# A change to a kernel

A Trainium2 kernel in raw Bass. Each change is traced through the code before it is run; then its result is given, and at the end why.

## The inputs

The reference program's inputs, by name, type and shape:

~~~text
L0_attn_x: float32 [2, 4096, 256]
L0_attn_weight_qkv: float32 [256, 768]
L0_attn_out_w: float32 [256, 256]
L0_attn_out_b: float32 [256]
L0_ffn_w1: float32 [1024, 256]
L0_ffn_b1: float32 [1024]
L0_ffn_w2: float32 [256, 1024]
L0_ffn_b2: float32 [256]
L1_attn_ln_gamma: float32 [256]
L1_attn_ln_beta: float32 [256]
L1_attn_W_up: float32 [256, 256]
L1_attn_b_up: float32 [256]
L1_attn_conv_w: float32 [128, 1, 3]
L1_attn_conv_b: float32 [128]
L1_attn_W_delta: float32 [128, 128]
L1_attn_b_delta: float32 [128]
L1_attn_W_B: float32 [128, 64]
L1_attn_W_C: float32 [128, 64]
L1_attn_A_log: float32 [128, 64]
L1_attn_D: float32 [128]
L1_attn_W_down: float32 [128, 256]
L1_attn_b_down: float32 [256]
L1_ffn_gate_w: float32 [16, 256]
L1_ffn_Wg: float32 [16, 512, 256]
L1_ffn_Wu: float32 [16, 512, 256]
L1_ffn_Wd: float32 [16, 256, 512]
L1_ffn_Ws_g: float32 [512, 256]
L1_ffn_Ws_u: float32 [512, 256]
L1_ffn_Ws_d: float32 [256, 512]
~~~

## The kernel

This version passes the check below. Parts that the changes do not touch are left out, as marked.

~~~python
from contextlib import ExitStack
import concourse.bass as bass
from concourse import mybir
F32 = mybir.dt.float32
F32R = mybir.dt.float32r
F16 = mybir.dt.float16
I32 = mybir.dt.int32
U32 = mybir.dt.uint32
ALU = mybir.AluOpType
ACT = mybir.ActivationFunctionType
AX_X = mybir.AxisListType.X
P = 128
BATCH = 2
SEQ = 4096
TOKENS = BATCH * SEQ
D = 256
DC = D // P
GROUP = 512
GT = GROUP // P
GROUPS = SEQ // GROUP
# ... lines 21 to 25 left out
        self.engine, self.passed, self.base = engine, {}, {}
# ... lines 27 to 32 left out
class Stage:
    def __init__(self, nc, ctx, sems, name):
        self.nc, self.ctx, self.sems, self.name = nc, ctx, sems, name
    def sb(self, name, shape, dtype=F32):
        return self.ctx.enter_context(self.nc.sbuf_tensor(f"{name}_sb", shape, dtype))
    def ring(self, name, n, shape, dtype=F32):
        return [self.sb(f"{name}{i}", shape, dtype) for i in range(n)]
    def ps(self, name, shape):
        return self.ctx.enter_context(self.nc.psum_tensor(name, shape, F32))
    def sem(self, name):
        return self.sems.enter_context(self.nc.semaphore(f"{self.name}_{name}"))
    def sem_ring(self, name, n):
        return [self.sem(f"{name}{i}") for i in range(n)]
# ... lines 46 to 76 left out
class Constants(Stage):
    def __init__(self, nc, ctx, sems):
        super().__init__(nc, ctx, sems, "consts")
# ... lines 80 to 91 left out
class Fence:
    def __init__(self, nc, sems):
        self.sem = sems.enter_context(nc.semaphore("stage_end"))
# ... lines 95 to 102 left out
class LayerNorm(Stage):
    def __init__(self, nc, ctx, sems, name):
        super().__init__(nc, ctx, sems, name)
# ... lines 106 to 136 left out
class KeysValues(Stage):
    def __init__(self, nc, ctx, sems):
        super().__init__(nc, ctx, sems, "kv")
# ... lines 140 to 159 left out
class Layer0Weights(Stage):
    def __init__(self, nc, ctx, sems, a):
        super().__init__(nc, ctx, sems, "w0")
# ... lines 163 to 182 left out
    def raw_room(self, room, ffn):
        self.raw_w1T = room.sb("w1T_raw", [P, DC, self.hidden])
        self.raw_w2T = room.sb("w2T_raw", [P, self.hb, D])
        self.raw_qkv = room.sb("qkv_raw", [P, 3 * DC, D])
        self.raw_wo = room.sb("wo_raw", [P, DC, D])
        self.low = room.sb("low_band", [P, 3 * DC, P], F16)
# ... lines 189 to 282 left out
class Ffn0(Stage):
    def __init__(self, nc, ctx, sems):
        super().__init__(nc, ctx, sems, "ffn")
# ... lines 286 to 288 left out
        self.xt_hi = self.ring("xt_hi_b", 2, [P, GROUP], F32R)
        self.xt_lo = self.ring("xt_lo_b", 2, [P, GROUP], F32R)
        self.xt_16 = self.ring("xt_16_b", 2, [P, GROUP], F16)
        self.x_16 = self.sb("x_16_b", [P, GT, P], F16)
        self.g_out = self.ring("g_out_b", G_BUFFERS, [P, GT, D])
        self.h_hi = self.ring("h_hi_b", SLOTS, [P, GROUP], F32R)
        self.h_lo = self.ring("h_lo_b", SLOTS, [P, GROUP], F32R)
        self.ln = LayerNorm(nc, ctx, sems, "ln0")
        self.s_x = self.sem_ring("x_landed", X_BUFFERS)
# ... lines 298 to 313 left out
def ffn0_order(b, hidden, out, load, after, begin):
    first = b * GROUPS
    for n in range(-GROUP_LEAD, ALL_HID + GATES_AT + 1):
# ... lines 317 to 320 left out
        for g in range(GROUPS):
            if 0 <= n - 8 * g + GROUP_LEAD < GROUP_LEAD:
                load(first + g, n - 8 * g + GROUP_LEAD)
# ... lines 324 to 327 left out
def ffn0_sync(e, w, k, wt, a, b, g_dram):
    x_dram = a["x"]
    def load(G, s):
        if s == 0:
            w.wait_ge(k.s_turned, 2 * (G - X_BUFFERS + 1))
            w.wait_ge(k.s_kv, KEEPS * (G - X_BUFFERS + 1))
            e.dma_start(k.x[G % X_BUFFERS][:, :, :], x_dram[G * GROUP:(G + 1) * GROUP, :].rearrange("(j p) d -> p j d", p=P)).then_inc(k.s_x[G % X_BUFFERS], 16)
    def save(G):
        w.wait_ge(k.s_gate, G + 1)
        e.dma_start(g_dram[G * GROUP:(G + 1) * GROUP, :].rearrange("(j p) d -> p j d", p=P),
# ... lines 338 to 342 left out
    ffn0_order(b, nothing, nothing, load, after, lambda n: weights0_sync(e, w, wt, a, n))
def ffn0_landings(k, b):
    n = (b + 1) * GROUPS
    return [(sem, 16 * len(range(i, n, X_BUFFERS))) for i, sem in enumerate(k.s_x)] + [
        (sem, 16 * n // G_BUFFERS) for sem in k.s_g_saved]
def ffn0_vector(e, w, k, wt, kv, b):
    def statistics(G, half):
        x = k.x[G % X_BUFFERS]
        w.wait_ge(k.s_x[G % X_BUFFERS], 16 * (G // X_BUFFERS + 1))
# ... lines 352 to 362 left out
    def load(G, s):
        first, half = part(LN_STATS_AT, s), part(LN_APPLY_AT, s)
        if first is not None:
            statistics(G, first)
        if half is not None:
            apply(G, half)
        if s == TURN0_AT + 2:
            w.wait_ge(k.s_xt_16, G + 1)
            w.wait_ge(k.s_xt_hi, 2 * G + 1)
            w.wait_ge(k.s_hid, 8 * (G - 1))
            e.tensor_tensor(k.xt_lo[G % 2][:, :], k.turn_bank[:, :], f32(k.xt_hi[G % 2][:, :]), ALU.subtract).then_inc(k.s_xt_lo, 1)
        if s == TURN1_AT + 2:
            cols = slice(G % GROUPS * GROUP, (G % GROUPS + 1) * GROUP)
            w.wait_ge(k.s_xt_hi, 2 * G + 2)
            e.tensor_tensor(kv.k_lo[:, cols], k.turn_bank[:, :], f32(kv.k_hi[:, cols]), ALU.subtract).then_inc(k.s_xt_lo, 1)
# ... lines 378 to 396 left out
    ffn0_order(b, hidden, nothing, load, after, lambda n: weights0_vector(e, w, wt, k, n))
def ffn0_gpsimd(e, w, k, wt, kv, consts, b):
# ... lines 399 to 410 left out
    def load(G, s):
        if s == LN_RSTD_AT:
            norm_rstd_gpsimd(e, w, k.ln, consts, GT, G)
        if s == KEEP_AT:
            keep(G)
        if s == TURN0_AT + 2:
            cols = slice(G % GROUPS * GROUP, (G % GROUPS + 1) * GROUP)
            w.wait_ge(k.s_xt_16, G + 1)
            e.tensor_scalar(kv.k16[:, cols], k.xt_16[G % 2][:, :], 1.0, 0.0, ALU.mult, ALU.add).then_inc(k.s_kv, 1)
# ... lines 420 to 425 left out
    ffn0_order(b, nothing, nothing, load, after, nothing)
def ffn0_tensor(e, w, k, wt, kv, consts, b):
    def load(G, s):
        if s not in (TURN0_AT, TURN1_AT):
            return
        c, x = (TURN0_AT, TURN1_AT).index(s), k.x[G % X_BUFFERS]
        w.wait_ge(k.ln.s_normed, GT * (G + 1))
        w.wait_ge(k.s_xt_lo, 2 * G + c)
        w.wait_ge(consts.ready, CONSTS_READY)
        for j in range(GT):
            turned = e.transpose(k.turn_bank[:, j * P:(j + 1) * P], x[:, j, c * P:(c + 1) * P], consts.identity[:, :])
        turned.then_inc(k.s_turned, 1)
    def hidden(H):
        G, f = divmod(H, 8)
        g = G % GROUPS
        cols = slice(g * GROUP, (g + 1) * GROUP)
# ... lines 442 to 466 left out
    ffn0_order(b, hidden, out, load, nothing, lambda n: weights0_tensor(e, w, wt, consts, k, n))
def ffn0_scalar(e, w, k, wt, kv, b):
    def load(G, s):
        if s == TURN0_AT + 1:
            w.wait_ge(k.s_turned, 2 * G + 1)
            w.wait_ge(k.s_kv, KEEPS * (G - 1))
            e.activation(k.xt_16[G % 2][:, :], k.turn_bank[:, :], ACT.Copy).then_inc(k.s_xt_16, 1)
            w.wait_ge(k.s_hid, 8 * (G - 1))
            e.activation(k.xt_hi[G % 2][:, :], k.turn_bank[:, :], ACT.Copy).then_inc(k.s_xt_hi, 1)
        if s == TURN1_AT + 1:
            g = G % GROUPS
            w.wait_ge(k.s_turned, 2 * G + 2)
            e.activation(kv.k_hi[:, g * GROUP:(g + 1) * GROUP], k.turn_bank[:, :], ACT.Copy).then_inc(k.s_xt_hi, 1)
# ... lines 480 to 501 left out
    ffn0_order(b, hidden, nothing, load, after, lambda n: weights0_scalar(e, w, wt, n))
# ... lines 503 to 505 left out
TILES = SEQ // P
STEPS = TILES * KEY_CHUNKS
class Attention(Stage):
    def __init__(self, nc, ctx, sems):
        super().__init__(nc, ctx, sems, "attn")
# ... lines 511 to 514 left out
        self.q_hi = self.ring("q_hi_b", 2, [P, DC, GROUP], F32R)
        self.q_lo = self.ring("q_lo_b", 2, [P, DC, GROUP], F32R)
# ... lines 517 to 526 left out
        self.ln = LayerNorm(nc, ctx, sems, "ln1")
# ... lines 528 to 530 left out
        self.s_scored = self.sem("scored")
        self.s_chunk_max = self.sem("chunk_max")
        self.s_max = self.sem("max")
        self.s_exp = self.sem("exp")
        self.s_corr = self.sem("corr")
        self.s_turned = self.sem("turned")
        self.s_pt_hi = self.sem("pt_hi")
        self.s_pt_lo = self.sem("pt_lo")
        self.s_pv = self.sem("pv")
        self.s_scaled = self.sem("acc_scaled")
        self.s_acc = self.sem("acc")
        self.s_sum = self.sem("sum")
        self.s_recip = self.sem("recip")
        self.s_y = self.sem("y")
        self.s_y_turned = self.sem("y_turned")
        self.s_yt_hi = self.sem("yt_hi")
        self.s_yt_lo = self.sem("yt_lo")
        self.s_out = self.sem("out")
        self.s_biased = self.sem("biased")
        self.s_gated = self.sem("gated")
        self.s_x1 = self.sem("x1")
        self.s_x = self.sem_ring("x_moved", 2)
        self.s_g = self.sem_ring("g_landed", 2)
        self.s_xn = self.sem("xn_saved")
        self.w_raw = self.ring("split_raw", 2, [P, 1024])
        self.w_hi = self.ring("split_hi", 2, [P, 1024], F32R)
        self.w_lo = self.ring("split_lo", 2, [P, 1024], F32R)
        self.s_w_raw = self.sem_ring("split_raw_landed", 2)
        self.s_split = self.sem("split")
        self.s_w_saved = self.sem_ring("split_saved", 2)
        self.outputs, self.q_asked = 0, 0
EXPERTS = 16
WEIGHTS = 3 * (EXPERTS + 1)
def raw_weight(a, r):
    expert, kind = divmod(r, 3)
    name = ("WgT", "WuT", "WdT")[kind]
    ap = a[name][expert] if expert < EXPERTS else a[("Ws_gT", "Ws_uT", "Ws_dT")[kind]]
    return ap.rearrange("(c p) n -> p c n", p=P)
def attention_order(b, scores, running_max, exponentials, turn, values, accumulate, queries, residual):
    first, last = b * STEPS, (b + 1) * STEPS - 1
    for band in range(DC):
        queries(b * GROUPS, band)
    scores(first, 0)
    scores(first, 1)
    running_max(first)
    exponentials(first)
    pending = None
    for i in range(first, last + 1):
        t, c = divmod(i, KEY_CHUNKS)
        if t % TILES + GT < TILES:
            if c == KEY_CHUNKS - 1 and t % GT == GT - 2:
                queries(t // GT + 1, 0)
            elif c == 0 and t % GT == GT - 1:
                queries(t // GT + 1, 1)
        if i < last:
            scores(i + 1, 0)
        turn(i, 0)
        if i < last:
            scores(i + 1, 1)
        turn(i, 1)
        if i < last:
            running_max(i + 1)
            exponentials(i + 1)
        values(i, 0)
        if pending is not None:
            next(pending, None)
        values(i, 1)
        accumulate(i)
        if c == KEY_CHUNKS - 1:
            if pending is not None:
                finish(pending)
            pending = residual(t)
# ... lines 603 to 609 stand in the diff
        view = raw_weight(a, r)
        e.dma_start(k.w_raw[r % 2][:, :].rearrange("p (c n) -> p c n", c=view.shape[1]), view).then_inc(k.s_w_raw[r % 2], 16)
    def split_save(r):
        w.wait_ge(k.s_split, 4 * (r + 1))
        e.dma_start(w_dram[0][r], f32(k.w_hi[r % 2][:, :])).then_inc(k.s_w_saved[r % 2], 16)
        e.dma_start(w_dram[1][r], f32(k.w_lo[r % 2][:, :])).then_inc(k.s_w_saved[r % 2], 16)
    def residual(t):
        if t % TILES and t <= WEIGHTS:
            split_save(t - 1)
        if t < WEIGHTS:
            split_load(t)
        rows = slice(t * P, (t + 1) * P)
        x, s_x, n = k.x[t % 2], k.s_x[t % 2], t // 2
        w.wait_ge(s_x, 32 * n)
        w.wait_ge(k.ln.s_normed, t - 1)
        e.dma_start(x[:, :], x_dram[rows, :]).then_inc(s_x, 16)
        w.wait_ge(k.s_gated, t - 1)
        e.dma_start(k.g[t % 2][:, :], g_dram[rows, :]).then_inc(k.s_g[t % 2], 16)
        yield
        yield
        w.wait_ge(k.s_x1, t + 1)
        e.dma_start(x1_dram[rows, :], x[:, :]).then_inc(s_x, 16)
# ... lines 632 to 637 stand in the diff
def attention_landings(k, b):
    n = (b + 1) * TILES
    saved = min(n, WEIGHTS)
    return [(k.s_x[0], 16 * n), (k.s_x[1], 16 * n), (k.s_g[0], 16 * n // 2),
            (k.s_g[1], 16 * n // 2), (k.s_xn, 16 * n)] + [
        (sem, 32 * len(range(i, saved, 2))) for i, sem in enumerate(k.s_w_saved)]
def attention_vector(e, w, k, wt, b):
    def queries(G, band):
        w.wait_ge(k.s_q_hi, DC * G + band + 1)
        w.wait_ge(k.s_scored, 8 * GT * (G - 1))
        e.tensor_tensor(k.q_lo[G % 2][:, band, :], k.misc[:, :], f32(k.q_hi[G % 2][:, band, :]), ALU.subtract).then_inc(k.s_q_lo, 1)
    def running_max(i):
        t, c = divmod(i, KEY_CHUNKS)
        v = k.cols[t % 2]
        w.wait_ge(k.s_scored, 2 * (i + 1))
        if c == 0:
            w.wait_ge(k.s_y, t - 1)
        e.tensor_reduce(v[:, 0, c:c + 1], k.scores[i % 2][:, :], AX_X, ALU.max, negate=True).then_inc(k.s_chunk_max, 1)
        w.wait_ge(k.s_chunk_max, i + 1)
        if c == 0:
            e.tensor_copy(v[:, 1, 0:1], v[:, 0, 0:1]).then_inc(k.s_max, 1)
        else:
            w.wait_ge(k.s_max, i)
            e.tensor_tensor(v[:, 1, c:c + 1], v[:, 1, c - 1:c], v[:, 0, c:c + 1], ALU.min).then_inc(k.s_max, 1)
    def turn(i, half):
        n = 2 * i + half
        w.wait_ge(k.s_pt_hi, n + 1)
        w.wait_ge(k.s_pv, n - 1)
        e.tensor_tensor(k.pt_lo[n % 2][:, :], k.pt[n % 2][:, :], f32(k.pt_hi[n % 2][:, :]), ALU.subtract).then_inc(k.s_pt_lo, 1)
    def accumulate(i):
        t, c = divmod(i, KEY_CHUNKS)
        v, acc = k.cols[t % 2], k.acc[t % 2]
        w.wait_ge(k.s_pv, 2 * (i + 1))
        if c == 0:
            w.wait_ge(k.s_x1, t - 1)
            e.tensor_copy(acc[:, :], k.y_bank[:, 0:D]).then_inc(k.s_scaled, 1)
            w.wait_ge(k.s_exp, i + 1)
            e.tensor_copy(v[:, 4, 0:1], v[:, 3, 0:1]).then_inc(k.s_sum, 1)
        else:
            w.wait_ge(k.s_corr, (KEY_CHUNKS - 1) * t + c)
            w.wait_ge(k.s_acc, i)
            e.scalar_tensor_tensor(acc[:, :], acc[:, :], v[:, 2, c:c + 1], k.y_bank[:, 0:D], ALU.mult, ALU.add).then_inc(k.s_scaled, 1)
            w.wait_ge(k.s_exp, i + 1)
            w.wait_ge(k.s_sum, i)
            e.scalar_tensor_tensor(v[:, 4, c:c + 1], v[:, 4, c - 1:c], v[:, 2, c:c + 1], v[:, 3, c:c + 1],
                                   ALU.mult, ALU.add).then_inc(k.s_sum, 1)
        w.wait_ge(k.s_scaled, i + 1)
        e.tensor_tensor(acc[:, P:D], acc[:, P:D], k.y_bank[:, D:D + P], ALU.add).then_inc(k.s_acc, 1)
    def residual(t):
        v, acc, x = k.cols[t % 2], k.acc[t % 2], k.x[t % 2]
        w.wait_ge(k.s_sum, KEY_CHUNKS * (t + 1))
        e.reciprocal(v[:, 0, KEY_CHUNKS:KEY_CHUNKS + 1], v[:, 4, KEY_CHUNKS - 1:KEY_CHUNKS]).then_inc(k.s_recip, 1)
        w.wait_ge(k.s_recip, t + 1)
        w.wait_ge(k.s_acc, KEY_CHUNKS * (t + 1))
        e.tensor_scalar(acc[:, :], acc[:, :], v[:, 0, KEY_CHUNKS:KEY_CHUNKS + 1], None, ALU.mult).then_inc(k.s_y, 1)
        yield
        w.wait_ge(k.s_yt_hi, t + 1)
        w.wait_ge(k.s_out, t)
        e.tensor_tensor(k.yt_lo[:, :, :], k.misc[:, 0:D].rearrange("p (c q) -> p c q", c=DC), f32(k.yt_hi[:, :, :]),
                        ALU.subtract).then_inc(k.s_yt_lo, 1)
        yield
        w.wait_ge(k.s_out, t + 1)
        e.tensor_tensor(acc[:, :], k.misc[:, D:2 * D], wt.out_b[:, :], ALU.add).then_inc(k.s_biased, 1)
        yield
        w.wait_ge(k.s_x1, t + 1)
        norm_statistics_vector(e, w, k.ln, [x[:, :]], t)
        w.wait_ge(k.s_xn, 16 * t)
        norm_apply_vector(e, w, k.ln, [x[:, :]], [k.xn[:, :]], t)
    attention_order(b, nothing, running_max, nothing, turn, nothing, accumulate, queries, residual)
def attention_gpsimd(e, w, k, consts, b):
    def split(r, half):
        raw, hi, lo = (t[r % 2][:, half * BANK:(half + 1) * BANK] for t in (k.w_raw, k.w_hi, k.w_lo))
# ... lines 710 to 714 left out
    def residual(t):
# ... lines 716 to 724 left out
        w.wait_ge(k.s_x[t % 2], 32 * n + 16)
# ... lines 726 to 729 left out
def attention_tensor(e, w, k, wt, kv, consts, b):
# ... lines 731 to 744 left out
    def queries(G, band):
        tokens = slice((G % GROUPS) * GROUP, (G % GROUPS + 1) * GROUP)
# ... lines 747 to 826 left out
ALL_CHUNKS = BATCH * CHUNKS
# ... lines 828 to 835 left out
class ScanWeights(Stage):
    def __init__(self, nc, ctx, sems):
        super().__init__(nc, ctx, sems, "w1")
# ... lines 839 to 923 left out
class Fills(Stage):
    def __init__(self, nc, ctx, sems, n):
        super().__init__(nc, ctx, sems, "fills")
# ... lines 927 to 975 left out
class Scan(Stage):
    def __init__(self, nc, ctx, sems, y_bank, decay_banks, c_bank):
        super().__init__(nc, ctx, sems, "scan")
# ... lines 979 to 1000 left out
        self.ln = LayerNorm(nc, ctx, sems, "ln_scan")
# ... lines 1002 to 1087 left out
def scan_sync(e, w, k, fills, wt, a, xn_dram, s_dram, b_dram):
    def prepare(c):
        for s in range(PREPARE_STEPS):
            if s == 0:
                if c > 0:
                    fills.wait_filled(w, "turned", c - 1, DC - 1)
                e.dma_start(k.xn[:, :, :], xn_dram[c * CHUNK:(c + 1) * CHUNK, :].rearrange("(j p) d -> p j d", p=P)).then_inc(k.s_xn, 16)
# ... lines 1095 to 1103 left out
    def load_residual(c):
        for pair in range(GT // 2):
            w.wait_ge(k.s_out[pair], 32 * c)
            e.dma_start(k.out[pair][:, :, :], rows(xn_dram, c, pair)).then_inc(k.s_out[pair], 16)
# ... lines 1108 to 1461 left out
                c_upper(c)
            yield from no_steps(after_part(c, s))
    def decay(S):
        c, n = divmod(S, STATES)
        w.wait_ge(k.s_delta, c + 1)
        w.wait_ge(k.s_scan, S - DECAY_BANKS + 1)
        e.activation(k.decay_banks[S % DECAY_BANKS][:, :], k.delta[c % 2][:, :], ACT.Exp, scale=wt.a[:, n:n + 1]).then_inc(k.s_decay, 1)
    def keep(i):
        m = i % PAIRS
        w.wait_ge(k.s_scan, PAIR * (i + 1))
        e.activation(k.state[:, m * PAIR:(m + 1) * PAIR], k.h[i % H_BUFFERS][:, :, CHUNK - 1], ACT.Copy).then_inc(k.s_kept, 1)
    def gated_upper(c):
        w.wait_ge(k.s_gated, c + 1)
        fills.wait_filled(w, "bc", min(c + 1, ALL_CHUNKS - 1), 1)
        if c > 0:
            fills.wait_filled(w, "down", c - 1, 1)
        e.activation(k.u_hi[:, :], X, ACT.Copy).then_inc(k.s_g_hi, 1)
    def y_out(c):
        w.wait_ge(k.s_y, STATES * (c + 1))
        w.wait_ge(k.s_delta, min(c + 2, ALL_CHUNKS))
        w.wait_ge(k.s_g_lo, c)
        e.activation(X, k.y_bank[:, :], ACT.Copy).then_inc(k.s_y_out, 1)
    def down(c):
        for s in range(DOWN_STEPS):
            if s == 0:
                y_out(c)
            if s == GATED_AT + 1:
                gated_upper(c)
            yield
    yield from scan_order(prepare, nothing, nothing, nothing, nothing, nothing, decay, nothing, nothing, keep, down)
CAPACITY = 2 * SEQ // EXPERTS
LISTS = BATCH * EXPERTS
SLOT_TILES = CAPACITY // P
HIDDEN = 512
HB = HIDDEN // P
ROWS16, COLS32 = 16, 32
SCORE_BITS = 30
BITS_RATE = 1.0
LISTS_RATE = 1.3
SHARED_RATE = 1.0
MOE_RATE = 1.0
ALL_GROUPS = TOKENS // GROUP
BLOCKS_OF = (DC, DC, HB)
BLOCKS = ALL_GROUPS + LISTS
PICK_BITS = 3
PICK_TIES = PICK_BITS + 2 * SCORE_BITS
PICK_RANKS = PICK_TIES + 3
PICK_SLOTS = PICK_RANKS + 9
PICK_LISTS = PICK_SLOTS + 5
QUARTERS = 4
QUARTER = SEQ // QUARTERS
TURNS = QUARTER // P
SIGN_SUM = 2 * CAPACITY - 1 - SEQ
NEXT_FLOAT = 1.25 * 2.0 ** -24
TIES_STEP = 1 + SCORE_BITS
BACK_STEP = TIES_STEP + 4
LISTS_STEP = BACK_STEP + 1
TURN_AT = (7, 8)
LOGITS_AT = 13
GATE_AT = (17, 18, 19, 20)
UP_AT = (29, 31, 33, 35)
DOWN_AT = (40, 41, 43, 44)
FETCH_AT = (0, 4, 19)
BLOCK_STEPS = 19
BLOCK_LENGTH = 48
def pipeline(blocks, step):
    for t in range(BLOCK_STEPS * (len(blocks) - 1) + BLOCK_LENGTH):
        for n, q in enumerate(blocks):
            if 0 <= t - BLOCK_STEPS * n < BLOCK_LENGTH:
                step(q, t - BLOCK_STEPS * n)
        yield
# ... lines 1533 to 1542 stand in the diff
        self.weight = self.sb("moe_weight", [P, LISTS * SLOT_TILES])
        with ExitStack() as blocks:
            room = Stage(nc, blocks, sems, "blocks")
            self.xt_hi = room.ring("moe_xt_hi", 2, [P, DC, CAPACITY], F32R)
            self.xt_lo = room.ring("moe_xt_lo", 2, [P, DC, CAPACITY], F32R)
            self.h_hi = room.sb("moe_h_hi", [P, HB, CAPACITY], F32R)
            self.h_lo = room.sb("moe_h_lo", [P, HB, CAPACITY], F32R)
            with ExitStack() as tmp:
                room = Stage(nc, tmp, sems, "chosen")
                self.scores = room.sb("moe_scores", [P, LISTS, SEQ // P])
                with ExitStack() as inner:
                    self.shared_room(Stage(nc, inner, sems, "shared"))
                with ExitStack() as inner:
                    self.choose_room(Stage(nc, inner, sems, "choose"))
            with ExitStack() as tmp:
                room = Stage(nc, tmp, sems, "experts")
                self.w_hi = room.ring("expert_hi", 4, [P, 1024], F32R)
                self.w_lo = room.ring("expert_lo", 4, [P, 1024], F32R)
        self.s_x = self.sem_ring("x_landed", 2)
        self.s_gather = self.sem_ring("gathered", 2)
        self.s_saved = self.sem_ring("saved", 2)
        self.s_scatter = self.sem_ring("scattered", 2)
        self.s_ws = self.sem_ring("shared_w_landed", 3)
        self.s_w = self.sem_ring("w_landed", 4)
        self.s_gate_raw = self.sem("gate_raw_landed")
        self.s_gate_w = self.sem("gate_w")
        self.s_xt_hi = self.sem("xt_hi")
        self.s_gate_max = self.sem("gate_max")
        self.s_gate_recip = self.sem("gate_recip")
        self.s_scores = self.sem("scores")
        self.s_gelu = self.sem("gelu")
        self.s_h_hi = self.sem("h_hi")
        self.s_h_lo = self.sem("h_lo")
        self.s_made = self.sem("made")
        self.s_pick = self.sem("pick")
        self.s_signs = self.sem("signs")
# ... lines 1579 to 1584 stand in the diff
        self.gate_lo = room.sb("gate_lo", [P, DC, EXPERTS], F32R)
        self.logits = room.ring("logits", 2, [P, GT, EXPERTS])
        self.small = room.ring("softmax_small", 2, [P, 2, GT])
        self.ws_hi = room.ring("shared_hi", 3, [P, 1024], F32R)
        self.ws_lo = room.ring("shared_lo", 3, [P, 1024], F32R)
    def choose_room(self, room):
        full = [P, LISTS, TILES]
        self.group, self.below = room.sb("group", [P, P]), room.sb("below", [P, P])
        self.lists = room.sb("lists", full)
        self.bits, self.trial, self.step = (room.sb(name, [P, 1], I32) for name in ("bits", "trial", "step"))
        self.count, self.need, self.tie, self.value = (room.sb(name, [P, 1]) for name in ("count", "need", "tie", "value"))
        self.room, self.offset = room.sb("room", [P, 1]), room.sb("offset", [P, 1])
        self.above, self.equal, self.rank, self.tmp = (room.sb(name, full) for name in ("above", "equal", "rank", "tmp"))
        self.row_i, self.iota_i = room.sb("row_i", [P, BATCH * TILES], I32), room.sb("iota_i", [P, COLS32], I32)
        self.row_f, self.iota_f = room.sb("row_f", [P, BATCH * TILES]), room.sb("iota_f", [P, COLS32])
        self.left = room.ring("onehot_left", 2, [P, TILES, 2 * ROWS16])
    def right(self, l):
        return self.x[l % 2][:, :, :].rearrange("p a b -> p (a b)").rearrange("p (t c) -> p t c", c=COLS32)
    def ws(self, kind):
        return [t[kind][:, :].rearrange("p (c n) -> p c n", c=BLOCKS_OF[kind]) for t in (self.ws_hi, self.ws_lo)]
    def expert_w(self, r):
        return [t[r % 4][:, :].rearrange("p (c n) -> p c n", c=BLOCKS_OF[r % 3]) for t in (self.w_hi, self.w_lo)]
def moe_order(pace, prepare, shared, choose, experts, last):
    yield from prepare
    yield from pipeline(range(ALL_GROUPS), shared)
    pace.rate = BITS_RATE
    for step, _ in enumerate(choose):
        if step == BACK_STEP:
            pace.rate = LISTS_RATE
        yield
    pace.rate = MOE_RATE
    yield from pipeline(range(ALL_GROUPS, BLOCKS), experts)
    yield from last
def prepare_steps():
    yield from no_steps(3)
CHOOSE_STEPS = LISTS_STEP + 2 * (LISTS + 1) + 1
def flat(t):
# ... lines 1622 to 1627 stand in the diff
            fills.wait_filled(w, "moe_turned", q - 2, DC - 1)
# ... lines 1629 to 1635 stand in the diff
            yield
    def keep(q, pair):
        fills.wait_emptied(w, "moe_down", q, 2 * pair)
        fills.wait_emptied(w, "moe_down", q, 2 * pair + 1)
        rows = acc_dram[q * GROUP + pair * 2 * P:q * GROUP + (pair + 1) * 2 * P, :]
        e.dma_start(rows.rearrange("(j p) d -> p j d", p=P), k.out[pair][:, :, :]).then_inc(k.s_saved[pair], 16)
    def shared(q, s):
        if s == 0 and q > 0:
            load(q)
        pair = part((DOWN_AT[1] + 2, DOWN_AT[3] + 2), s)
        if pair is not None:
            keep(q, pair)
    def choose():
        yield from no_steps(CHOOSE_STEPS - 1)
        wait_lists(w, fills)
        for kind in range(2):
            e.dma_start(list_dram[kind].rearrange("l (a c) -> a l c", a=ROWS16),
                        k.lists[kind * ROWS16:(kind + 1) * ROWS16, :, :]).then_inc(k.s_lists, 16)
        w.wait_ge(k.s_lists, 32)
        slots = lambda kind: list_dram[kind].rearrange("l (p j) -> p l j", p=P)
        as_lists = lambda ap: ap.rearrange("p (l j) -> p l j", j=SLOT_TILES)
        e.dma_start(as_lists(k.tmp[:, 0:SLOT_TILES, :].rearrange("p a b -> p (a b)")), slots(0)).then_inc(k.s_back, 16)
        e.dma_start(as_lists(k.weight[:, :]), slots(1)).then_inc(k.s_back, 16)
        yield
    def fetch(r):
        if r == 0:
            w.wait_ge(k.s_pick, PICK_LISTS + 2 * LISTS + 1)
            wait_lists(w, fills)
            w.wait_ge(k.s_hot, 2 * LISTS)
        wait_expert_slot(w, fills, r)
        for half, slot in enumerate((k.w_hi[r % 4], k.w_lo[r % 4])):
            e.dma_start(f32(slot[:, :]), w_dram[half][r]).then_inc(k.s_w[r % 4], 16)
    def routed(q, s):
        expert, b = divmod(q - ALL_GROUPS, BATCH)
        kind = part(FETCH_AT, s)
        if b == 0 and kind is not None:
            fetch(3 * expert + kind)
    yield from moe_order(pace, prepare(), shared, choose(), routed, last)
def moe_landings(k):
    each = 16 * ALL_GROUPS
    return [(k.s_x[0], each // 2), (k.s_x[1], each // 2), (k.s_saved[0], each), (k.s_saved[1], each),
            (k.s_gather[0], 64 * LISTS // 2), (k.s_gather[1], 64 * LISTS // 2), (k.s_scatter[0], 32 * LISTS),
            (k.s_scatter[1], 32 * LISTS), (k.s_gate_raw, 16), (k.s_lists, 32), (k.s_back, 32)] + [
        (sem, 32) for sem in k.s_ws] + [(sem, 32 * 3 * EXPERTS // 4) for sem in k.s_w]
def wait_gate(w, fills, q):
    for f in (HB - 2, HB - 1):
        fills.wait_filled(w, "moe_gate", q, f)
def wait_up(w, fills, q):
    for f in (HB - 2, HB - 1):
        fills.wait_filled(w, "moe_up", q, f)
def wait_down(w, fills, q):
    for j in range(GT):
        fills.wait_filled(w, "moe_down", q, j)
def wait_lists(w, fills):
    for l in (LISTS - 2, LISTS - 1):
        fills.wait_emptied(w, "list", l)
def wait_expert_slot(w, fills, r):
    expert, kind = divmod(r, 3)
    if r < 4:
        return
    if kind == 0:
        wait_down(w, fills, ALL_GROUPS + 2 * (expert - 2) + 1)
    elif kind == 1:
        wait_gate(w, fills, ALL_GROUPS + 2 * (expert - 1) + 1)
    else:
        wait_up(w, fills, ALL_GROUPS + 2 * (expert - 1) + 1)
def moe_scalar(e, w, k, fills, pace, last):
    def turn(q, c):
        fills.wait_filled(w, "moe_turned", q, c)
        if q > 1:
            wait_up(w, fills, q - 2)
# ... lines 1707 to 1716 left out
    def scores(q):
        lg, sm = k.logits[q % 2], k.small[q % 2]
        b, tile = divmod(q * GT, TILES)
# ... lines 1720 to 1771 left out
    def weigh(q, j):
        x, pair = q - ALL_GROUPS, j // 2
        expert, b = divmod(x, BATCH)
# ... lines 1775 to 1806 left out
def moe_gpsimd(e, w, k, fills, consts, pace, xn_dram, acc_dram, last):
# ... lines 1808 to 1817 left out
    def choose():
# ... lines 1819 to 1827 left out
        e.affine_select(out=k.below[:, :], in_=k.group[:, :], compare_op=ALU.is_gt, fill=0.0,
                        base=0, pattern=[[1, P]], channel_multiplier=-1).then_inc(k.s_made, 1)
        e.iota(k.row_i[:, :], [[P, BATCH * TILES]], base=0, channel_multiplier=1).then_inc(k.s_made, 1)
        e.iota(k.iota_i[:, :], [[1, COLS32]], base=0, channel_multiplier=0).then_inc(k.s_made, 1)
        yield from no_steps(CHOOSE_STEPS - 3 - 2 * LISTS)
        over_tiles = lambda ap: ap.unsqueeze(2).broadcast_to([P, TILES, ROWS16])
        for l in range(LISTS):
# ... lines 1835 to 1839 left out
            e.tensor_tensor(A[:, :, 0:ROWS16], hot, over_tiles(k.row_f[:, b * TILES:(b + 1) * TILES]), ALU.mult).then_inc(k.s_hot, 1)
# ... lines 1841 to 1848 left out
    def gather(x, j):
        expert, b = divmod(x, BATCH)
# ... lines 1851 to 1855 left out
        e.indirect_dma_start(k.x[x % 2][:, j, :], None, xn_dram,
                             indirect((b * EXPERTS + expert) * SLOT_TILES + j)).then_inc(k.s_gather[x % 2], 16)
    def scatter(q, j):
        x, pair = q - ALL_GROUPS, j // 2
        expert, b = divmod(x, BATCH)
# ... lines 1861 to 1881 left out
def moe_vector(e, w, k, fills, consts, pace, last):
# ... lines 1883 to 1900 left out
    def choose():
# ... lines 1902 to 1943 left out
        e.scalar_tensor_tensor(k.room[:, :], fills.bank("before", "equal")[:, 0:1], -1.0, k.need[:, :],
# ... lines 1945 to 1947 left out
        e.scalar_tensor_tensor(T, R, k.room[:, :], E, ALU.is_le, ALU.mult).then_inc(k.s_pick, 1)
# ... lines 1949 to 1955 left out
        e.tensor_copy(k.offset[:, :], fills.bank("before", "above")[:, 0:1]).then_inc(fills.emptied("before", "above"), 1)
# ... lines 1957 to 1975 left out
        over_tiles = lambda ap, n: ap.unsqueeze(2).broadcast_to([P, TILES, n])
        over_cols = lambda ap, n: ap.unsqueeze(1).broadcast_to([P, TILES, n])
# ... lines 1978 to 2003 left out
def moe_tensor(e, w, k, fills, consts, pace):
    def turn(q, c):
        x = q - ALL_GROUPS
        if x < 0:
            w.wait_ge(k.s_x[q % 2], 16 * (q // 2 + 1))
# ... lines 2009 to 2030 left out
    def weights(q, kind):
# ... lines 2032 to 2035 left out
        r = 3 * (x // BATCH) + kind
# ... lines 2037 to 2083 left out
    def choose():
# ... lines 2085 to 2106 left out
        from_counts(k.below, ends, "before", "equal")
        yield
        w.wait_ge(k.s_pick, PICK_RANKS + 7)
        from_counts(k.below, ends, "before", "above")
# ... lines 2111 to 2117 left out
        for l in range(LISTS):
# ... lines 2119 to 2123 left out
            for t in range(TILES):
                last = e.matmul(bank[0:2 * ROWS16, 0:COLS32], k.left[l % 2][:, t, :], k.right(l)[:, t, :],
                                start=(t == 0), stop=(t == TILES - 1))
# ... lines 2127 to 2135 left out
class Combine(Stage):
    def __init__(self, nc, ctx, sems, attn):
        super().__init__(nc, ctx, sems, "combine")
# ... lines 2139 to 2141 left out
        used = [(attn.s_recip, BATCH * TILES), (attn.s_xn, 16 * BATCH * TILES), (attn.s_x[0], 16 * BATCH * TILES),
                (attn.s_x[1], 16 * BATCH * TILES), (attn.s_g[0], 8 * BATCH * TILES), (attn.s_g[1], 8 * BATCH * TILES)]
        steps = BATCH * STEPS
        used += [(attn.s_chunk_max, steps), (attn.s_max, steps), (attn.s_exp, steps), (attn.s_scaled, steps), (attn.s_acc, steps),
                 (attn.s_sum, steps), (attn.s_scored, 2 * steps), (attn.s_turned, 2 * steps)]
        self.bases = used
        sems = [sem for sem, _ in used]
        self.s_landed, self.s_saved = sems[0:5], sems[5:10]
        self.s_silu, self.s_pool, self.s_vector = sems[10:13]
# ... lines 2151 to 2153 left out
def final_rows(dram, g):
    rows = dram[g * GROUP:(g + 1) * GROUP, :]
# ... lines 2156 to 2179 left out
def combine_sync(e, w, k, scan, moe, x1_dram, s_dram, moe_dram, out_dram):
    def load(g):
        n = g % FINAL_SLOTS
        if g >= FINAL_SLOTS:
            w.wait_ge(k.s_saved[n], 16 * (g // FINAL_SLOTS))
        e.dma_start(k.m[n][:, :, :], final_rows(moe_dram, g)).then_inc(k.s_landed[n], 16)
        e.dma_start(k.x[n][:, :, :], final_rows(x1_dram, g)).then_inc(k.s_landed[n], 16)
        if g < LAST:
            for pair in range(GT // 2):
                w.wait_ge(scan.s_out[pair], 32 * (g + 1))
            e.dma_start(k.s[n][:, :, :], final_rows(s_dram, g)).then_inc(k.s_landed[n], 16)
# ... lines 2191 to 2193 left out
    def begin():
        combine_bases(w, k)
        for pair in range(GT // 2):
            w.wait_ge(moe.s_scatter[pair], 32 * LISTS)
        for g in range(AHEAD_GROUPS):
            load(g)
    def first(g):
        if 0 < g < LAST:
            store(g - 1)
        if g + AHEAD_GROUPS < ALL_GROUPS:
            load(g + AHEAD_GROUPS)
# ... lines 2205 to 2256 left out
def layer1_steps(scan, moe, pace):
    due = 0.0
    for _ in scan:
        due += pace.rate
        while due >= 1.0:
            next(moe, None)
            due -= 1.0
    finish(moe)
def two_layers(nc, a, out_dram):
    scratch = lambda name, shape: nc.dram_tensor(name, shape, F32, kind="Internal").ap()
    g_dram = scratch("g_scratch", [TOKENS, D])
    x1_dram = scratch("x1_scratch", [TOKENS, D])
    xn_dram = scratch("xn1_scratch", [TOKENS, D])
    s_dram = scratch("s_scratch", [TOKENS, D])
    acc_dram = scratch("moe_scratch", [TOKENS, D])
    b_dram = scratch("b_scratch", [ALL_CHUNKS, STATES, CHUNK])
    list_dram = scratch("list_scratch", [2, LISTS, CAPACITY])
    w_dram = [scratch(f"w_{half}_scratch", [WEIGHTS, P, 1024]) for half in ("hi", "lo")]
    with ExitStack() as ctx:
        consts = Constants(nc, ctx, ctx)
        fence = Fence(nc, ctx)
        with ExitStack() as stage:
            kv = KeysValues(nc, stage, ctx)
            w0 = Layer0Weights(nc, stage, ctx, a)
            with ExitStack() as half:
                ffn = Ffn0(nc, half, ctx)
                w0.raw_room(Stage(nc, half, ctx, "w0_raw"), ffn)
            with ExitStack() as half:
                attn = Attention(nc, half, ctx)
        with ExitStack() as stage:
            w1 = ScanWeights(nc, stage, ctx)
            room = Stage(nc, stage, ctx, "layer1")
            y_bank = room.ps("y_bank", [P, BANK])
            decay_banks = [room.ps(f"decay_bank{i}", [P, CHUNK]) for i in range(DECAY_BANKS)]
            c_bank = room.ps("c_pair", [P, PAIR, CHUNK])
            fills = Fills(nc, stage, ctx, 2)
            scan = Scan(nc, stage, ctx, y_bank, decay_banks, c_bank)
            moe = Experts(nc, stage, ctx)
            combine = Combine(nc, stage, ctx, attn)
        def tensor(e):
            w, pace = Waits(e), Pace()
            for b in range(BATCH):
                ffn0_tensor(e, w, ffn, w0, kv, consts, b)
                fence.compute(e, w, 1 + 2 * b)
                attention_tensor(e, w, attn, w0, kv, consts, b)
                fence.compute(e, w, 2 + 2 * b)
            layer1_steps(scan_tensor(e, w, scan, fills, w1, consts), moe_tensor(e, w, moe, fills, consts, pace), pace)
        def scalar(e):
            w, pace = Waits(e), Pace()
            for b in range(BATCH):
                ffn0_scalar(e, w, ffn, w0, kv, b)
                fence.compute(e, w, 1 + 2 * b)
                attention_scalar(e, w, attn, b)
                fence.compute(e, w, 2 + 2 * b)
            layer1_steps(scan_scalar(e, w, scan, fills, w1), moe_scalar(e, w, moe, fills, pace, combine_scalar(e, w, combine)), pace)
        def vector(e):
            w, pace = Waits(e), Pace()
            for b in range(BATCH):
                ffn0_vector(e, w, ffn, w0, kv, b)
                fence.compute(e, w, 1 + 2 * b)
                attention_vector(e, w, attn, w0, b)
                fence.compute(e, w, 2 + 2 * b)
            layer1_steps(scan_vector(e, w, scan, fills, w1, consts), moe_vector(e, w, moe, fills, consts, pace, combine_vector(e, w, combine, fills, scan)), pace)
        def gpsimd(e):
            w, pace = Waits(e), Pace()
            constants_gpsimd(e, w, consts)
            for b in range(BATCH):
                ffn0_gpsimd(e, w, ffn, w0, kv, consts, b)
                fence.compute(e, w, 1 + 2 * b)
                attention_gpsimd(e, w, attn, consts, b)
                fence.compute(e, w, 2 + 2 * b)
            experts = moe_gpsimd(e, w, moe, fills, consts, pace, xn_dram, acc_dram, combine_gpsimd(e, w, combine))
            layer1_steps(scan_gpsimd(e, w, scan, fills, w1, consts), experts, pace)
        def sync(e):
            w, pace = Waits(e), Pace()
# ... lines 2332 to 2338 stand in the diff
            layer1_steps(scan_sync(e, w, scan, fills, w1, a, xn_dram, s_dram, b_dram), experts, pace)
            for sem, value in scan_weights_landings(w1) + scan_landings(scan) + moe_landings(moe):
                w.wait_ge(sem, value)
            e.drain()
        block = ctx.enter_context(nc.Block())
        block.tensor(tensor)
        block.scalar(scalar)
        block.vector(vector)
        block.gpsimd(gpsimd)
        block.sync(sync)
def kernel(**inputs):
    import numpy as np
    import concourse.bacc as bacc
    from concourse.bass_utils import run_bass_kernel_spmd
    rest = slice(D // 4, 3 * D // 4)
    order = np.concatenate([np.arange(0, D // 4), np.arange(3 * D // 4, D), np.arange(rest.start, rest.stop)])
    l0a, l0f = (lambda n: np.asarray(inputs["L0_attn_" + n])), (lambda n: np.asarray(inputs["L0_ffn_" + n]))
    l1a, l1f = (lambda n: np.asarray(inputs["L1_attn_" + n])), (lambda n: np.asarray(inputs["L1_ffn_" + n]))
    arrays = {
        "x": l0a("x").reshape(TOKENS, D)[:, order],
        "qkvT": l0a("weight_qkv")[order].T,
        "woT": l0a("out_w").T[:, order],
        "out_b": l0a("out_b")[order],
        "w1": l0f("w1")[:, order],
        "w1T": l0f("w1").T[order],
        "b1": l0f("b1"),
        "w2T": l0f("w2").T[:, order],
        "b2": l0f("b2")[order],
        "ln_gamma": l1a("ln_gamma")[order],
        "ln_beta": l1a("ln_beta")[order],
        "W_up": l1a("W_up")[order],
        "b_up": l1a("b_up"),
        "conv_w": l1a("conv_w")[:, 0, :],
        "conv_b": l1a("conv_b"),
        "W_delta": l1a("W_delta"),
        "b_delta": l1a("b_delta"),
        "W_B": l1a("W_B"),
        "W_C": l1a("W_C"),
        "A_log": l1a("A_log"),
        "D": l1a("D"),
        "W_down": l1a("W_down")[:, order],
        "b_down": l1a("b_down")[order],
        "gateT": l1f("gate_w")[:, order].T,
        "WgT": l1f("Wg")[:, :, order].transpose(0, 2, 1),
        "WuT": l1f("Wu")[:, :, order].transpose(0, 2, 1),
        "WdT": l1f("Wd")[:, order, :].transpose(0, 2, 1),
        "Ws_gT": l1f("Ws_g")[:, order].T,
        "Ws_uT": l1f("Ws_u")[:, order].T,
        "Ws_dT": l1f("Ws_d")[order].T,
    }
    nc = bacc.Bacc("TRN2", target_bir_lowering=False, num_devices=1)
    a = {}
    for name in LAYER0_INPUTS + LAYER1_INPUTS:
        arrays[name] = np.ascontiguousarray(arrays[name])
        a[name] = nc.dram_tensor(name, arrays[name].shape, mybir.dt.from_np(arrays[name].dtype), kind="ExternalInput").ap()
    out_dram = nc.dram_tensor("x2", [TOKENS, D], F32, kind="ExternalOutput").ap()
    two_layers(nc, a, out_dram)
    result = run_bass_kernel_spmd(nc, [arrays], core_ids=[0]).results[0]["x2"]
    out = np.empty_like(result)
    out[:, order] = result
    return out.reshape(BATCH, SEQ, D)
~~~

## The check

Each version is built for the chip and then run in the instruction-level simulator with its race detector on. The run must end, and the outputs must be finite and agree with the reference within bounds. A version can fail by a data race, a semaphore race, a deadlock, NaN or inf, wrong values, a read of memory that it has not written, or a refusal by the build. The simulator fills memory that was never written with NaN and refuses most reads of bytes that still belong to an earlier tile.

## Change 1, to the kernel above

~~~diff
--- before.py
+++ after.py
@@ -603,7 +603,8 @@
     finish(pending)
 def nothing(*_):
     return None
-def attention_sync(e, w, k, b, a, g_dram, x1_dram, xn_dram, w_dram):
+FIRST_BLOCK_TILE = BATCH * TILES - 4
+def attention_sync(e, w, k, moe, b, a, g_dram, x1_dram, xn_dram, w_dram):
     x_dram = a["x"]
     def split_load(r):
         w.wait_ge(k.s_split, 4 * (r - 1))
@@ -632,6 +633,8 @@
         yield
         w.wait_ge(k.ln.s_normed, t + 1)
         e.dma_start(xn_dram[rows, :], k.xn[:, :]).then_inc(k.s_xn, 16)
+        if t == FIRST_BLOCK_TILE:
+            moe_load_first(e, moe, xn_dram)
     attention_order(b, nothing, nothing, nothing, nothing, nothing, nothing, nothing, residual)
     if (b + 1) * TILES <= WEIGHTS:
         split_save((b + 1) * TILES - 1)
@@ -1533,10 +1536,13 @@
 class Pace:
     def __init__(self):
         self.rate = SHARED_RATE
+EARLY_FLOATS = 21296
 class Experts(Stage):
     def __init__(self, nc, ctx, sems):
         super().__init__(nc, ctx, sems, "moe")
-        self.x = self.ring("moe_x", 2, [P, GT, D])
+        with ExitStack() as top:
+            self.early_room(Stage(nc, top, sems, "early"))
+        self.x.append(self.sb("moe_x1", [P, GT, D]))
         self.g = self.ring("moe_g", HB, [P, CAPACITY])
         self.out = self.ring("moe_out", 2, [P, 2, D])
         self.rows = self.sb("moe_rows", [P, LISTS * SLOT_TILES], U32)
@@ -1579,6 +1585,9 @@
         self.s_hot = self.sem("one_hot")
         self.s_lists = self.sem("lists_saved")
         self.s_back = self.sem("lists_back")
+    def early_room(self, room):
+        self.below = room.sb("below_moe_x", [P, EARLY_FLOATS])
+        self.x = [room.sb("moe_x0", [P, GT, D])]
     def shared_room(self, room):
         self.gate_raw = room.sb("gate_raw", [P, DC, EXPERTS])
         self.gate_hi = room.sb("gate_hi", [P, DC, EXPERTS], F32R)
@@ -1622,6 +1631,8 @@
     return t[:, :, :].rearrange("p l t -> p (l t)")
 def turns(t, half):
     return flat(t).rearrange("p (m k) -> p m k", k=TURNS)[:, :, half * GT:(half + 1) * GT]
+def moe_load_first(e, k, xn_dram):
+    e.dma_start(k.x[0][:, :, :], xn_dram[0:GROUP, :].rearrange("(j p) d -> p j d", p=P)).then_inc(k.s_x[0], 16)
 def moe_sync(e, w, k, fills, a, pace, xn_dram, acc_dram, list_dram, w_dram, last):
     def load(q):
         if q >= 2:
@@ -1629,7 +1640,6 @@
         e.dma_start(k.x[q % 2][:, :, :], xn_dram[q * GROUP:(q + 1) * GROUP, :].rearrange("(j p) d -> p j d", p=P)).then_inc(k.s_x[q % 2], 16)
     def prepare():
         e.dma_start(k.gate_raw[:, :, :], a["gateT"].rearrange("(c p) n -> p c n", p=P)).then_inc(k.s_gate_raw, 16)
-        load(0)
         for kind in range(3):
             for half, slot in enumerate((k.ws_hi[kind], k.ws_lo[kind])):
                 e.dma_start(f32(slot[:, :]), w_dram[half][3 * EXPERTS + kind]).then_inc(k.s_ws[kind], 16)
@@ -2332,7 +2342,7 @@
             for b in range(BATCH):
                 ffn0_sync(e, w, ffn, w0, a, b, g_dram)
                 fence.queue(e, w, 1 + 2 * b, ffn0_landings(ffn, b) + weights0_landings(w0))
-                attention_sync(e, w, attn, b, a, g_dram, x1_dram, xn_dram, w_dram)
+                attention_sync(e, w, attn, moe, b, a, g_dram, x1_dram, xn_dram, w_dram)
                 fence.queue(e, w, 2 + 2 * b, attention_landings(attn, b))
             last = combine_sync(e, w, combine, scan, moe, x1_dram, s_dram, acc_dram, out_dram)
             experts = moe_sync(e, w, moe, fills, a, pace, xn_dram, acc_dram, list_dram, w_dram, last)
~~~

### Trace

1. The diff in order:
 - Hunk 1: adds `FIRST_BLOCK_TILE = BATCH * TILES - 4` and passes `moe` into `attention_sync`.
 - Hunk 2: after the xn store of that tile, the sync queue calls `moe_load_first`.
 - Hunk 3: adds `EARLY_FLOATS = 21296`; `moe_x0` goes above a dummy tensor in an ExitStack that closes at once, and `moe_x1` takes the old base.
 - Hunk 4: `early_room` sets `self.below` and `self.x`.
 - Hunk 5: `moe_load_first` copies `xn_dram[0:GROUP]` into `k.x[0]`, with 16 on `s_x[0]`.
 - Hunk 6: `load(0)` leaves `prepare`.
 - Hunk 7: the call gets `moe`.

2. Does the call run exactly once? TILES = 4096/128 = 32, so the constant is 60. Batch 0 runs tiles 0 to 31 and never matches. Batch 1 runs 32 to 63 and matches at 60. The generator for tile 60 issues its x and g loads first, then passes two bare yields, stores x1, yields, stores xn, and then meets `if t == FIRST_BLOCK_TILE`. `if pending is not None: finish(pending)` runs any unfinished one to its end before it is replaced. One issue, one increment of 16.

3. Is `xn_dram[0:512]` written by then? Rows 0 to 511 are tiles 0 to 3 of batch 0. Each store is `.then_inc(k.s_xn, 16)`. `attention_landings(k, 0)` holds `(k.s_xn, 16 * n)` with n = 32, so 512, and it is handed to `fence.queue(e, w, 2, ...)` on this same sync engine. The body of the fence is left out; its list argument is the landings to be waited for. Independently, the vector engine's `w.wait_ge(k.s_xn, 16 * t)` precedes normalisation of tile t, and sync waits `k.ln.s_normed, t + 1` before the store of tile 60. That gives s_xn >= 960 from 60 earlier stores. At most 60 stores can have been issued at that point, so 960 means all of tiles 0 to 59 landed. The DRAM read is closed by printed lines even without the fence.

4. Semaphore counts of `moe.s_x[0]`. Previously block 0 brought 16 through `load(0)`, block 2 another 16, up to block 14. Now the first 16 comes earlier. `shared` has `if s == 0 and q > 0: load(q)`, so block 0 is not loaded twice. Block 2 still waits for `moe_turned` of q - 2 = 0 before overwriting slot 0, and the tensor engine's `w.wait_ge(k.s_x[q % 2], 16 * (q // 2 + 1))` asks 16 for q = 0. Total for slot 0 is 8 x 16 = 128 = `each // 2`. `moe.s_x` and `attn.s_x` are different rings with different stage prefixes, and `Combine` takes only `attn` semaphores. No second incrementer is in flight for the first wait, since load(2) follows the turn of block 0.

5. Does `prepare_steps` or any count of yields depend on the removed line? `load` contains no yield, so the pace of the sync generator is the same.

6. Now the address of `moe_x0`, relative to the base of Experts. The dummy is 21296 x 4 = 85184 bytes; x0 occupies 85184 to 89280 and its allocation is released at once, so everything later in Experts has to stay below 85184 while x0 is live. Adding up:
 - x1 4096, g 4 x 2048, out 2 x 2048, rows 512, weight 512: 17408.
 - xt_hi and xt_lo 16384: 33792. h_hi and h_lo 16384: 50176.
 - scores 32 x 32 x 4 = 4096: 54272.
 - shared room: gate 3 x 128, logits 2 x 256, small 2 x 32, ws 6 x 4096 = 25536: 79808.

7. The choose room begins again at 54272: group and below 1024, lists 4096, giving 59392. Four full tensors give 16384, row and iota tensors 768, left 2 x 4096: 84736. Nine `[P, 1]` tensors remain. At 4 bytes each the end is 84772; at 32 bytes each it is 85024. Both are under 85184, by 412 or 160 bytes. Only a padding of 50 bytes or more per small tensor would cross, and the printed lines give no such padding. This matters because `right(l)` writes x0 while `left` is live.

8. The experts room is 8 x 4096 = 32768. Started at 54272 it would end at 87040 and cover part of x0 with `expert_lo3`.

9. Correction to step 8: `scores` lives in the `tmp` stack named "chosen", which closes before the second `with ExitStack() as tmp`. The experts room therefore begins at 50176 and ends at 82944, 2240 bytes below x0. The gathers into `k.x[x % 2]` are clear of the weights.

10. Does Combine, allocated after Experts from 17408 upward, reach x0? Its tensors are left out. Even if it does, `begin` on sync waits `moe.s_scatter[pair], 32 * LISTS` for both pairs before any load, and every routed output has then been made from x0's turned copies. That overlap would be ordered.

11. Space: the old peak was 4096 of x0 included with the 84736 plus padding, 89120 at 32-byte padding. The new peak is 89280, a growth of 160 bytes. The total cannot be formed, since ScanWeights and Scan sizes are left out.

12. The serious question: which layer 0 bytes lie under x0 during tiles 60 to 63? The layer 0 and layer 1 stages share a base. KeysValues, Layer0Weights and Attention are live when the new DMA writes. The sizes needed on both sides (kv, w0, the first part of Attention, w1, Scan) are left out, so the position cannot be computed. The end of Attention as printed is `split_raw`, `split_hi`, `split_lo`.

13. If x0 fell on the split ring, would the placement be safe? Splits end at r = 50, saved at t = 51. `split_save` waits `s_split`, which covers reads of `w_raw`. The saves themselves read `w_hi` and `w_lo` and signal `s_w_saved`; for r = 49 and 50 the printed sync code before tile 60 has no wait on them. Over `w_raw` it would be ordered. The printed lines do not show that such an overlap exists. The 160 bytes beyond the choose room fit a constant chosen to clear a second boundary, such as the top of Attention; this stays an inference.

14. Ffn0 of batch 1 may reach x0's bytes, but the load is issued after fence 3, whose landings list covers its DMAs. Layer 1 tensors below Experts stay allocated there, so x0 does not meet them.

15. Operand legality: a sync HWDGE load, DRAM to SBUF, 128 partitions, rows of 1 KiB, same shapes as the old load. `self.below` is reassigned in `choose_room` before any use. `moe` exists before the closures run.

16. Weighing: counts, DRAM order and layout inside Experts all close. The riskiest access is the early write to `moe_x0` over layer 0's live memory, whose bounds are unseen; inside layer 1 it is closed by `EARLY_FLOATS = 21296` against 85024 and 82944, and its reader by `w.wait_ge(k.s_x[q % 2], 16 * (q // 2 + 1))`. The forecast is a pass, with a data race on an attention buffer as the leading alternative.

Verdict before the run: it passes the check (chance of passing: 68 in 100).

### Result

The version passed the check. It also gave the right result on a Trainium2 chip.

## Why change 1 passed

A near version failed with a data race:

~~~text
RaceCondition: Single-core race (core 0)
WRITE(moe_x10_sb) without proper synchronization with prior op READ(moe_xt_hi0_sb) which is DVE instruction #2678, but this WRITE is only synchronized with DVE instructions through #2669. The current op is SDMA packets on HWDGE queue of SP (qSPDynamicHW) engines 0,1,2,3,4,5,6,7,8,9,10,11,12,13,14,15 (#475 on engine 0).
Prior Instruction I-42146 : DVE TensorTensor wait:S[moe_xt_hi]>=1 out=[dt.float32r@moe_xt_lo0_sb_set:[[1024, 128], [1, 512]]] in=[dt.float32@layer1_bank0_set:[[512, 128], [1, 512]], dt.float32@moe_xt_hi0_sb_set:[[1024, 128], [1, 512]]] op=AluOpType.subtract  update:S[fills_emptied0]++1
[cut]
~~~

From that version to this one:

~~~diff
--- before.py
+++ after.py
@@ -1543,4 +1543,5 @@
         with ExitStack() as top:
             self.early_room(Stage(nc, top, sems, "early"))
+        self.x.append(self.sb("moe_x1", [P, GT, D]))
         self.g = self.ring("moe_g", HB, [P, CAPACITY])
         self.out = self.ring("moe_out", 2, [P, 2, D])
@@ -1564,5 +1565,4 @@
                 self.w_hi = room.ring("expert_hi", 4, [P, 1024], F32R)
                 self.w_lo = room.ring("expert_lo", 4, [P, 1024], F32R)
-        self.x += self.ring("moe_x1", 1, [P, GT, D])
         self.s_x = self.sem_ring("x_landed", 2)
         self.s_gather = self.sem_ring("gathered", 2)
~~~

The easiest break is placing the two `moe_x` buffers now that they are no longer one ring. `moe_x1` is safe because `self.x.append(self.sb("moe_x1", [P, GT, D]))` runs before `g`, in a stack that stays open. Every later Experts tensor therefore starts above it.

In the near version, `self.x += self.ring("moe_x1", 1, [P, GT, D])` ran after the `blocks` stack had closed. By then g, out, rows and weight filled 8192 + 4096 + 512 + 512 = 13312 bytes, so `moe_x10` took 13312 to 17408. That is exactly where `moe_xt_hi0` (4096 bytes) had been placed and freed.

The message shows the SP load writing `moe_x10_sb` with no order after I-42146, a DVE subtract that reads `moe_xt_hi0_sb`. Its `wait:S[moe_xt_hi]>=1` points to block 0. The write is likely load(1), since the guard `if q >= 2:` gives that load no wait for a turned block.

The rule comes from the code and the message: a tensor allocated after a stack closes reuses its bytes, and waits written for one buffer need not protect the other.

`moe_x0` is deliberately allocated that way, but `EARLY_FLOATS` lifts it to 85184. The choose room ends at 85024 with 32-byte padding and the experts room at 82944. Its early write over layer 0 memory rests on unprinted sizes; the run reported no race.

The trace in hindsight. The forecast was right. Steps 6, 7 and 9 decided it: 17408, 50176, 54272, 84736 and 82944 all recount, as do the margins of 412, 160 and 2240 bytes.

Step 6 counted `moe_x1` first in the permanent 17408 bytes, but no step asked what keeps it apart from `moe_xt_hi0`, which is the near version's fault.

Steps 12 and 13 rested on left-out sizes, and the link from the 160 bytes to the top of Attention was a guess. The pass settles that the checker found no unordered overlap there, but not where `moe_x0` lies. Steps 10 and 14 rested on Combine's unprinted tensors and the fence's unprinted body. The padding per small tensor in step 7 stays unprinted; no overlap was reported.

To carry over. When a ring is split so that one buffer can be placed by hand, work out the byte range of every resulting buffer from the stacks open at its allocation. Compare it with each tensor live at the same time, including those of rooms already closed in the allocation code, and check the first load that has no wait.
